# A change to a kernel

A Trainium2 kernel in raw Bass. Each change is traced through the code before it is run; then its result is given, and at the end why.

## The inputs

From the reference program:

~~~python
kernel_name = 'mk_decoder_preln_d2_seqx_r8_778fd9'
~~~

The reference program's inputs, by name, type and shape:

~~~text
x: float32 [128, 64, 128]
ctx_1024: float32 [128, 64, 128]
mask_Bx1xS2_bk0: bool [128, 1, 64]
L0_attn_wq: float32 [128, 128]
L0_attn_bq: float32 [128]
L0_attn_wk: float32 [64, 128]
L0_attn_bk: float32 [64]
L0_attn_wv: float32 [64, 128]
L0_attn_bv: float32 [64]
L0_attn_wo: float32 [128, 128]
L0_attn_bo: float32 [128]
L0_attn_ln_g: float32 [128]
L0_attn_ln_b: float32 [128]
L0_xattn_Wq: float32 [128, 128]
L0_xattn_bq: float32 [128]
L0_xattn_Wk: float32 [128, 128]
L0_xattn_bk: float32 [128]
L0_xattn_Wv: float32 [128, 128]
L0_xattn_bv: float32 [128]
L0_xattn_We: float32 [128, 256]
L0_xattn_be: float32 [128]
L0_ffn_gamma: float32 [128]
L0_ffn_beta: float32 [128]
L0_ffn_w_q: float32 [2048, 128]
L0_ffn_keys: float32 [8, 32, 2, 128]
L0_ffn_key_in: float32 [1024, 128]
L0_ffn_key_out: float32 [1024, 128]
L1_attn_q_w: float32 [128, 128]
L1_attn_q_b: float32 [128]
L1_attn_k_w: float32 [128, 128]
L1_attn_k_b: float32 [128]
L1_attn_v_w: float32 [128, 128]
L1_attn_v_b: float32 [128]
L1_attn_o_w: float32 [128, 128]
L1_attn_o_b: float32 [128]
L1_xattn_W_out: float32 [128, 128]
L1_xattn_scale: float32 []
L1_xattn_log_C: float32 []
L1_ffn_router_w: float32 [128, 8]
L1_ffn_up_w: float32 [8, 128, 512]
L1_ffn_down_w: float32 [8, 512, 128]
~~~

## The kernel

This version passes the check below. Parts that the changes do not touch are left out, as marked.

~~~python
from contextlib import ExitStack
import numpy as np
import concourse.bass as bass
from concourse import mybir
P = 128
SEQ = 64
HEADS = 16
DH = P // HEADS
PAIRS = HEADS // 2
SETS = 2
PER_SET = HEADS // SETS
PARTS = 3
# ... lines 13 to 16 left out
NKEY = 32
BLOCK = 32
PH = 8
TOPK = 8
NEXP = NKEY * NKEY
CHUNKS = NEXP // P
# ... lines 23 to 47 left out
        self.t, self.u, self.pair = t, u, pair
    def now(self, base=0):
        return self.t + (base + 1)
    def before(self, n, base=0):
        return self.t + (base + 1 - n)
# ... lines 53 to 58 left out
def need(eng, sem, value):
    if isinstance(value, int) and value <= 0:
        return
    eng.wait_ge(sem, value)
def tile_col(block, T):
    return block.rearrange("p (t o) -> p t o", o=1)[:, T.t, :]
def staggered(nc, eng, tiles, segments, unrolled=0):
    lag = max(l for l, _ in segments)
    peel = max(lag + 2 + lag % 2, unrolled)
    for s in range(peel):
        for l, seg in segments:
            if s >= l:
                seg(Tile(s - l, (s - l) % 2, (s - l) // 2))
    with nc.Fori(peel // 2, tiles // 2, engines=[eng.engine]) as i:
        for u in range(2):
            for l, seg in segments:
                seg(Tile(2 * i + (u - l), (u - l) % 2, i + (u - l) // 2))
    for s in range(tiles, tiles + lag):
        for l, seg in segments:
            if s - l < tiles:
                seg(Tile(s - l, (s - l) % 2, (s - l) // 2))
def build(nc, x, ctxT, ctx, mask, consts, rows, cols, wq0, wk0, wv0, wo0, xWq, xWk, xWvT, xWeT, wqk, keysT, key_inT,
          key_out, wq1, wk1, wv1, wo1, wout, scal, router, up, down, out):
    NT = x.shape[0] // P
    NG = NT // GROUP
    with ExitStack() as es:
        def sb(name, shape, dt=F32):
            return es.enter_context(nc.sbuf_tensor(name, shape, dt))
        def sem(name):
            return es.enter_context(nc.semaphore(name))
# ... lines 89 to 99 left out
        Mk = sb("Mk", [P, 2 * PH * NKEY])
# ... lines 101 to 128 left out
        ident = C("ident")
        WORK = 19200
        work_space = ExitStack()
        w8 = work_space.enter_context(nc.sbuf_tensor("w8", [P, 2 * NEXP], F32))
# ... lines 133 to 139 left out
        kin = w8[:, 0:NEXP]
        kout = w8[:, 1024:2048].rearrange("p (c d) -> p c d", c=CHUNKS)
        top = [0]
        def carve(n):
            a = top[0]
            top[0] += n
            assert top[0] <= WORK, top[0]
            return work[:, a:a + n]
# ... lines 148 to 170 left out
        rqk = carve(2 * PH * P).rearrange("p (n d) -> p n d", n=2 * PH)
        rkey = carve(2 * PH * NKEY).rearrange("p (n d) -> p n d", n=2 * PH)
# ... lines 173 to 192 left out
        NS = PH * NKEY
        BEST = 2 * PH * TOPK
# ... lines 195 to 198 left out
        DIFF = carve(2 * (BEST + 2 * NS)).rearrange("p (u n) -> p u n", u=2)
        EX = carve(2 * (BEST + 5 * NS)).rearrange("p (u n) -> p u n", u=2)
        V8 = carve(2 * BEST).rearrange("p (u n k) -> p u n k", u=2, k=TOPK)
        CD = carve(PH * PAIRED).rearrange("p (h n) -> p h n", h=PH)
        T8 = carve(2 * PH * TOPK).rearrange("p (u h k) -> p u h k", u=2, k=TOPK)
# ... lines 204 to 218 stand in the diff
        def keys_diff(u):
            return DIFF[:, u, BEST:].rearrange("p (s h k) -> p s h k", s=2, h=PH)
        def keys_of(u):
            return EX[:, u, BEST:BEST + 2 * NS].rearrange("p (s h k) -> p s h k", s=2, h=PH)
        def best_of(u):
            return EX[:, u, 0:BEST].rearrange("p (s h k) -> p s h k", s=2, h=PH)
        def terms_of(u):
            return EX[:, u, BEST + NS:BEST + 5 * NS].rearrange("p (n h k) -> p n h k", n=4, h=PH)
        WIDE_Y, REST, DEEP_X = 1, 2, 3
        FAR = 2.0 ** 100
        NEXT_BELOW = 1.0 - 2.0 ** -24
        chosen_terms = XY[:, 2:6].rearrange("p n h k -> p (n h) k")
# ... lines 231 to 237 stand in the diff
        RING = 2
        SLOTS = 4
        STEPS = 2 * MOE
        AHEAD = 4
# ... lines 242 to 260 left out
        h_up = sb("h_up", [P, RING, 2, WIDE], F32R)
        w_low, d_low = sb("w_low", [P, MOE, HID], F32R), sb("d_low", [P, MOE, HC, P], F32R)
        h_low = sb("h_low", [P, RING, 2, WIDE], F32R)
        assert RING * 2 * WIDE == after_aTg
        sb("routing_work", [P, lg_end - after_aTg])
        a_up, a_low = sb("a_up", [P, 2, WIDE], F32R), sb("a_low", [P, 2, WIDE], F32R)
        gT = sb("gates_turned", [P, 2, WIDE])
        prod, acc, GB = sb("weighted", [P, WIDE]), sb("summed", [P, 2, WIDE]), sb("gates_spread", [P, SLOTS, WIDE])
        assert lg_end + (7 + SLOTS) * WIDE >= attn_end
        w_up, d_up = sb("w_up", [P, MOE, HID], F32R), sb("d_up", [P, MOE, HC, P], F32R)
        assert lg_end + 4 * WIDE + 2 * MOE * HID + (5 + SLOTS) * WIDE <= WORK
        gate_rows = nc.dram_tensor("gate_rows", [NT // QUAD, MOE, WIDE], F32).ap()
        ps = es.enter_context(nc.psum_tensor("ps", [P, 8, 512], F32))
        def bank(b, a, n=P):
            return ps[:, b, a:a + n]
        psS = ps[:, 0:2, :].rearrange("p b (n k) -> p (b n) k", k=SEQ)
        psPT = ps[:, 2:4, :]
        psST = ps[:, 0:2, :]
# ... lines 279 to 285 left out
        psOh = ps[:, 7, 0:PAIRS * 2 * (DH + 1)].rearrange("p (i b d) -> p i b d", i=PAIRS, b=2)
        def group_bank(b, n=P):
            return ps[:, b, 0:GROUP * n].rearrange("p (t d) -> p t d", t=GROUP)
        psE, psVT, psSx, psVx, psAx, psXT, psXO = (group_bank(0), group_bank(1), group_bank(2, SEQ), group_bank(3), group_bank(4),
                                                   group_bank(5), group_bank(6))
        psAg, psYg = [group_bank(4), group_bank(5)], [group_bank(6), group_bank(7)]
        psRg = [group_bank(6, MOE), group_bank(7, MOE)]
        psBN = group_bank(7)
        psTurn, psRoute = group_bank(6), group_bank(6, MOE)
# ... lines 295 to 301 stand in the diff
        psD = [bank(4 + n, 0, WIDE) for n in range(2)]
        gates_of = t64[:, 0:8, :].rearrange("p n t -> p (n t)")[:, 0:2 * QUAD * MOE].rearrange("p (u t n) -> p u t n", u=2, t=QUAD)
        psGT = ps[0:MOE, 7, 0:WIDE]
        psB = bank(7, 0, WIDE).rearrange("p (t d) -> p t d", t=QUAD)
        cTv = cT[:, :].rearrange("p (t b q) -> p t b q", b=2, q=SEQ)
        cTt = cT[:, :].rearrange("p (t d) -> p t d", d=P)
        xTt = xT_all.rearrange("p (t d) -> p t d", d=P)
        cT_quad = cT[:, :].rearrange("p (t d) -> p t d", d=WIDE)
        xs_quad = xs[:, :, :].rearrange("p (s t) d -> p s t d", t=QUAD)
        xs_g, o_g, xT_g, cT_g = by_group(xs), by_group(o_all), by_group(xTt), by_group(cTt)
# ... lines 312 to 322 left out
        phase = sem("phase_ready")
# ... lines 324 to 347 left out
        cand_ready, cand_seen, far_ready, rest_ready, terms_ready = (
            sem("candidates_ready"), sem("candidates_seen"), sem("far_ready"), sem("rest_ready"), sem("terms_ready"))
        rank_seen, keys_turned = sem("rank_seen"), sem("keys_turned")
        less_second, in2_ready, top_ready, hot_ready = (
            sem("less_second"), sem("in_top2_ready"), sem("top_ready"), sem("one_hot_ready"))
# ... lines 353 to 360 stand in the diff
        up_done, hid_ready, h_up_ready, h_split, down_done = (
            sem("up_done"), sem("hidden_ready"), sem("hidden_up_ready"), sem("hidden_split"), sem("down_done"))
        gb_in = [sem(f"gates_spread{n}_in") for n in range(SLOTS)]
        prod_ready, acc_done, back_done, out_ready = sem("prod_ready"), sem("acc_done"), sem("back_done"), sem("out_ready")
        PHASE = dict(attn0=1, norm0=2, out0=3, cross0=4, memory=5, attn1=6, cross1=7, routing=8, experts=9)
# ... lines 366 to 374 left out
        def _(sp):
# ... lines 376 to 390 left out
            for n in range(X_PARTS):
                part = slice(n * NT // X_PARTS, (n + 1) * NT // X_PARTS)
                sp.dma_start(xs[:, part, :], xv[:, part, :]).then_inc(x_in[n], 16)
            for dst, src in loads:
                sp.dma_start(dst, src).then_inc(loaded, 16)
            sp.dma_start(cT[:, :], ctxT).then_inc(ctx_loaded, 16)
            sp.wait_ge(phase, PHASE["norm0"])
            sp.dma_start(kin, key_inT).then_inc(tables, 16)
# ... lines 399 to 404 stand in the diff
            sp.wait_ge(phase, PHASE["cross1"])
            ctx_v, ctxT_v = ctx.rearrange("(t p) d -> t p d", p=P), ctxT.rearrange("p (t c) -> t p c", c=P)
            def ctx_load(T):
                need(sp, vb_ready, T.before(2, ATTN["cross1"]))
                sp.dma_start(ctile[:, T.u, :], ctx_v[T.t]).then_inc(ctx_in[T.u], 16)
            def keys_load(T):
                need(sp, sT_done, T.before(2))
                sp.dma_start(ctx_keys[:, T.u, :], ctxT_v[T.t]).then_inc(keys_in[T.u], 16)
            staggered(nc, sp, NT, [(0, ctx_load), (0, keys_load)])
            ov = out.rearrange("(t p) d -> p t d", p=P)
            def keep_gate_rows(T):
                sp.wait_ge(gT_ready, T.now())
                sp.dma_start(gate_rows[T.t], gT[0:MOE, T.u, :]).then_inc(rows_out, 16)
            def spread_gates(T):
                sp.wait_ge(rows_out, T.step(16, 16))
                for e in range(MOE):
                    need(sp, prod_ready, T.step(MOE, e + 1 - SLOTS))
                    sp.dma_start(GB[:, e % SLOTS, :], gate_rows[T.t, e].unsqueeze(0).to_broadcast([P, WIDE])).then_inc(gb_in[e % SLOTS], 16)
            def store(T):
                sp.wait_ge(out_ready, T.now())
                sp.dma_start(ov.rearrange("p (s t) d -> p s t d", t=QUAD)[:, T.t], xs_quad[:, T.t]).then_inc(stored, 16)
            staggered(nc, sp, NT // QUAD, [(0, keep_gate_rows), (0, spread_gates), (2, store)])
            sp.wait_ge(stored, 16 * (NT // QUAD))
        @block.gpsimd
        def _(pool):
# ... lines 430 to 437 left out
            pool.tensor_tensor(part_rows, ident[:, 0:PARTS], ident[:, SEQ:SEQ + PARTS], ALU.add)
            pool.tensor_copy(bias_parts[:, 0], R("bv0")).then_inc(bias_step, 1)
            pool.wait_ge(bias_step, 1)
            pool.tensor_tensor(bias_rest[:, 0], R("bv0"), bias_parts[:, 0], ALU.subtract).then_inc(bias_step, 1)
# ... lines 442 to 444 left out
            pool.tensor_tensor(bias_rest[:, 1], bias_rest[:, 0], bias_parts[:, 1], ALU.subtract).then_inc(bias_step, 1)
# ... lines 446 to 451 left out
            pool.tensor_tensor(bias_rest[:, 0], bias_rest[:, 0], bias_rest[:, 2], ALU.add).then_inc(bias_step, 1)
            pool.wait_ge(bias_step, 6)
            pool.tensor_tensor(bias_b[:, :], bias_b[:, :], bias_rest[:, 0], ALU.add).then_inc(bias_ready, 1)
# ... lines 455 to 464 left out
            def add_output_bias(T):
                pool.wait_ge(xn_ready, T.now(NORM["attn0"]))
                pool.tensor_tensor(xs[:, T.t, :], xs[:, T.t, :], R("bo0"), ALU.add).then_inc(x_biased, 1)
            pool.wait_ge(phase, PHASE["attn0"])
            staggered(nc, pool, NT, [(0, spread(ATTN["attn0"])), (0, add_output_bias)])
# ... lines 470 to 472 left out
            def moments(T):
# ... lines 474 to 481 left out
                pool.tensor_tensor(total, st[:, :, 1], st[:, :, 4], ALU.add)
                pool.tensor_tensor(apart, st[:, :, 1], st[:, :, 4], ALU.subtract)
                pool.tensor_tensor(square, st[:, :, 2], st[:, :, 5], ALU.add).then_inc(moment_step, 1)
# ... lines 485 to 487 left out
                pool.tensor_scalar(square, square, 1.0 / P, EPS, ALU.mult, ALU.add).then_inc(moment_step, 1)
# ... lines 489 to 491 left out
                pool.tensor_tensor(square, square, apart, ALU.add).then_inc(moment_step, 1)
# ... lines 493 to 499 left out
            staggered(nc, pool, NG, [(0, moments)])
            pool.wait_ge(phase, PHASE["memory"])
            def candidates(T):
# ... lines 503 to 506 left out
                pool.tensor_tensor(CD[:, :, 0:TOP2 * TOPK].rearrange("p h (i j) -> p h i j", i=TOP2),
                                   x[:, :, 0:TOP2].unsqueeze(3).to_broadcast([P, PH, TOP2, TOPK]),
                                   y.unsqueeze(2).to_broadcast([P, PH, TOP2, TOPK]), ALU.mult)
                pool.tensor_tensor(CD[:, :, TOP2 * TOPK:].rearrange("p h (i j) -> p h i j", i=DEEP),
                                   x[:, :, TOP2:].unsqueeze(3).to_broadcast([P, PH, DEEP, TOP2]),
                                   y[:, :, 0:TOP2].unsqueeze(2).to_broadcast([P, PH, DEEP, TOP2]), ALU.mult).then_inc(cand_ready, 1)
            def terms(T):
                u = T.u
# ... lines 515 to 530 stand in the diff
                pool.tensor_tensor(deep, rest, second[:, 1], ALU.mult).then_inc(terms_ready, 1)
# ... lines 532 to 539 stand in the diff
            def ctx_values(T):
                u = T.u
                pool.wait_ge(ctx_in[u], T.pair * 16 + 16)
                need(pool, pv_done, T.before(2, ATTN["cross1"]))
                need(pool, w_split, T.before(LATER + 1))
# ... lines 545 to 557 left out
            def lower_weights(T):
# ... lines 559 to 562 left out
                pool.tensor_tensor(w_low_parts[:, T.t], up_parts[:, T.t], w_up_parts[:, T.t], ALU.subtract)
                pool.tensor_tensor(d_low_parts[:, T.t], down_parts[:, T.t], d_up_parts[:, T.t], ALU.subtract).then_inc(w_split, 1)
            staggered(nc, pool, NT, [(0, ctx_values), (LATER, lower_weights)])
        @block.scalar
        def _(act):
            act.wait_ge(loaded, 16 * N_LOADS)
            act.activation(sc[:, 2:3], sc[:, 1:2], ACT.Exp).then_inc(bound_ready, 1)
            act.activation(maskq_b[:, :], C("mask_q"), ACT.Copy)
            act.activation(maskk_b[:, :, :].rearrange("p g c -> p (g c)"), C("mask_k"), ACT.Copy).then_inc(masks_ready, 1)
            act.wait_ge(folds_done, 1)
            act.activation(small[:, A1, :], bank(0, 0), ACT.Copy)
            act.activation(small[:, A2, :], bank(0, P), ACT.Copy)
            act.activation(sc[:, 30:31], bank(5, 0, 1), ACT.Copy)
            act.activation(Mk[:, :], ps[:, 1, :], ACT.Copy).then_inc(folds_ready, 1)
# ... lines 577 to 579 left out
            def copy_aT(base, projected, projected_base):
                def seg(T):
                    act.wait_ge(aT_raw, T.now(base))
                    need(act, projected, T.before(2, projected_base))
                    act.activation(aT[:, T.u, :], psA, ACT.Copy).then_inc(aT_ready, 1)
# ... lines 585 to 590 left out
            def copy_probsT(base, half):
                def seg(T):
# ... lines 593 to 595 left out
                    act.activation(PT[:, T.u, half * 512:half * 512 + 512], psPT[:, half, :], ACT.Copy).then_inc(turned_ready, 1)
# ... lines 597 to 611 left out
            def copy_v(base):
                def seg(T):
                    act.wait_ge(v_done, T.now(base))
                    need(act, pv_done, T.before(2, base))
                    for h in range(2):
                        part = slice(SEQ * h, SEQ * h + SEQ)
                        ins = act.activation(VBp[part, T.u, :, :, h, 0:DH], psV[part, :].rearrange("p (b i d) -> p b i d", b=2, i=PAIRS), ACT.Copy)
# ... lines 619 to 628 left out
            def copy_oT(base):
                def seg(T):
                    act.wait_ge(oT_done, T.now(base))
                    need(act, y_done, T.before(2, PROJ["cross1"]))
                    act.activation(OT[:, T.u, :], psOT, ACT.Copy).then_inc(oT_ready, 1)
# ... lines 634 to 636 left out
            act.wait_ge(phase, PHASE["attn0"])
            b0 = ATTN["attn0"]
            staggered(nc, act, NT, [(6, copy_probsT(b0, 1)), (5, exps(b0)), (2, copy_aT(NORM["attn0"], v_done, b0)), (0, scaled_rows),
# ... lines 640 to 647 left out
            staggered(nc, act, NG, [(0, squares)])
# ... lines 649 to 653 left out
            staggered(nc, act, NG, [(1, copy_ints)])
            deviations(5)
            act.wait_ge(phase, PHASE["cross0"])
            def copy_xnT(T):
                act.wait_ge(aT_raw, T.now(NORM["cross0"]))
                need(act, e_done, T.before(2))
                act.activation(aTg[:, T.u], psAx, ACT.Copy).then_inc(aT_ready, 1)
# ... lines 661 to 668 left out
            def x_exps(T):
# ... lines 670 to 672 left out
                act.activation(Vt[:, u], psVx, ACT.Copy).then_inc(v_ready, 1)
# ... lines 674 to 680 left out
            def copy_pT(T):
                act.wait_ge(pT_raw, T.now())
                need(act, xo_done, T.before(2))
                act.activation(PBT[:, T.u], psXT, ACT.Copy).then_inc(pT_ready, 1)
# ... lines 685 to 691 left out
            def keep_xT(T):
                act.wait_ge(bn_raw, T.now())
                act.activation(xT_g[:, T.t], psBN, ACT.Copy).then_inc(bn_ready, 1)
            staggered(nc, act, NG, [(1, copy_xnT), (3, copy_pT), (2, x_exps), (1, entangle), (6, keep_xT), (5, normed_rows)])
# ... lines 696 to 698 left out
            act.activation(KI.rearrange("p (j i) -> p i j", j=NKEY), kin.rearrange("p (i j) -> p i j", j=NKEY), ACT.Copy).then_inc(keys_turned, 1)
            deviations(6, 1)
            act.wait_ge(phase, PHASE["memory"])
            def normed(T):
                need(act, sim_done, T.before(2))
                act.activation(xb[:, T.u, :], xTt[:, T.t, :], ACT.Identity, scale=sc[:, 13:14], bias=sc[:, 14:15])\
                    .then_inc(xb_ready, 1)
            def key_exps(T):
# ... lines 707 to 709 left out
                act.activation(EX[:, T.u, 0:BEST + 2 * NS], DIFF[:, T.u], ACT.Exp).then_inc(ex_ready, 1)
            def exps_before_gelu(T):
                if T.u == 1:
                    key_exps(T)
            def exps_after_gelu(T):
                if T.u == 0:
                    key_exps(T)
            def best_one_hot(T):
                act.wait_ge(d_ready, T.now())
                need(act, scaled_ready, T.before(2))
                act.activation(hots[:, :, T.u], keys_diff(T.u), ACT.Relu, scale=FAR, bias=1.0).then_inc(top_ready, 1)
            def scaled_one_hots(T):
                u = T.u
                act.wait_ge(hot_ready, T.now())
                act.wait_ge(rz_ready, T.now())
                need(act, sides_ready, T.before(1))
                for h in range(PH):
                    ins = act.activation(one_hot_sides[:, :, :, h, :], one_hots_of(u)[:, :, :, h, :], ACT.Copy, scale=RZ[:, u, h:h + 1])
                ins.then_inc(scaled_ready, 1)
            def above_floor(T):
                u = T.u
                act.wait_ge(floor_ready, T.now())
                act.wait_ge(terms_ready, T.now())
                need(act, xy_ready, T.before(1))
                for h in range(PH):
# ... lines 735 to 744 stand in the diff
            b1 = ATTN["attn1"]
            staggered(nc, act, NT, [(3, copy_probsT(b1, 1)), (0, copy_aT(NORM["attn1"], v_done, b1)), (5, turned_output), (2, exps(b1)),
                                    (0, copy_k("attn1")), (0, copy_q("attn1")), (1, copy_v(b1)), (2, copy_probsT(b1, 0))])
            deviations(8)
            act.wait_ge(experts_in, 32)
            for e in range(0, MOE, 2):
                act.activation(w_up[:, e:e + 2].rearrange("p e h -> p (e h)"), up_w[:, e:e + 2].rearrange("p e h -> p (e h)"), ACT.Copy)
            for e in range(0, MOE, 2):
                ins = act.activation(d_up[:, e:e + 2].rearrange("p e c d -> p (e c d)"),
                                     down_w[:, e:e + 2].rearrange("p e c d -> p (e c d)"), ACT.Copy)
            ins.then_inc(w_step, 1)
            act.wait_ge(phase, PHASE["cross1"])
# ... lines 757 to 765 left out
            staggered(nc, act, NT, [(2, tanhs), (4, copy_oT(OUTT["cross1"])), (2, bounded_exps)])
            deviations(9)
            act.wait_ge(phase, PHASE["routing"])
            def keep_aT(g, bank):
                act.wait_ge(aT_raw, NORM["routing"] + g + 1)
                act.activation(cT_g[:, g], bank, ACT.Copy).then_inc(aT_ready, 1)
# ... lines 772 to 782 left out
            def upper_half(T, k):
# ... lines 784 to 786 left out
                act.activation(h_up[:, n], hid[n], ACT.Copy).then_inc(h_up_ready, 1)
# ... lines 788 to 798 left out
            staggered(nc, act, NT // QUAD, [(0, of(gelu, 0)), (0, of(upper_half, 0)), (0, between)], unrolled=BESIDE + 1)
        @block.tensor
        def _(pe):
# ... lines 802 to 806 left out
            for n in range(2 * PH):
# ... lines 808 to 812 left out
            def transposed(base, banks):
                def seg(T):
                    pe.wait_ge(xn_ready, T.now(base))
                    need(pe, aT_ready, T.before(len(banks), base))
                    for t in range(GROUP):
                        ins = pe.transpose(banks[T.u % len(banks)][:, t, :], xng[:, T.u, t, :], ident)
                    ins.then_inc(aT_raw, 1)
                return seg
            def transposed_beside_q(name, nbase):
                base = ATTN[name]
                def seg(T):
# ... lines 824 to 827 left out
                    pe.transpose(psA, xn[:, T.u, :], ident).then_inc(aT_raw, 1)
# ... lines 829 to 884 left out
            def scoresT(base):
                def seg(T):
                    u = T.u
                    pe.wait_ge(keys_in[u], T.pair * 16 + 16)
# ... lines 889 to 935 left out
            def outputT(base, nbase):
                def seg(T):
                    pe.wait_ge(o_ready, T.now(base))
                    if base == ATTN["cross1"]:
                        need(pe, oT_ready, T.before(1, OUTT["cross1"]))
                        pe.sem_inc(pe_seen, 1)
                        for b in range(2):
                            for h in range(2):
                                side = slice(SEQ * h, SEQ * h + SEQ)
                                ins = pe.matmul(psOT[side, SEQ * b:SEQ * b + SEQ], O[side, T.u, 0, SEQ * b:SEQ * b + SEQ], ident[side, side],
                                                start=True, stop=True)
                    else:
                        need(pe, oT_ready, T.before(1, OUTT["attn1"]))
                        pe.wait_ge(kc_ready, T.ahead(4, base, NT))
                        ins = pe.transpose(psOT1, O[:, T.u, 0], ident)
# ... lines 951 to 963 left out
            pe.wait_ge(phase, PHASE["attn0"])
            pe.wait_ge(bias_ready, 1)
            n0 = NORM["attn0"]
            staggered(nc, pe, NT, [(0, transposed_beside_q("attn0", n0)), (2, project_v("attn0", n0, small[:, WV0, :], bias_b)),
                                   (1, project_q("attn0", n0, wq0_s)), (4, values_of_pairs(b0)), (3, probsT(b0, 0)),
                                   (0, project_k("attn0", n0, wk0_s)), (3, probsT(b0, 1)), (1, scores(b0, False))])
            pe.wait_ge(phase, PHASE["out0"])
# ... lines 971 to 976 left out
            staggered(nc, pe, NG, [(1, transposed(NORM["out0"], psAg)), (2, project_ints)])
            pe.wait_ge(phase, PHASE["cross0"])
# ... lines 979 to 986 left out
            def x_scores(T):
# ... lines 988 to 997 left out
                for t in range(GROUP):
                    ins = pe.transpose(psVx[:, t, :], VT[:, u, t, :], ident)
                ins.then_inc(v_raw, 1)
            def x_probsT(T):
                pe.wait_ge(p_ready, T.now())
                need(pe, pT_ready, T.before(1))
                for t in range(GROUP):
                    ins = pe.transpose(psXT[:, t, :], PB[:, T.u, t, :], ident)
# ... lines 1006 to 1013 left out
            def turn_rows_bn(T):
                pe.wait_ge(bn_xn, T.now())
                need(pe, bn_ready, T.before(1))
                for t in range(GROUP):
                    ins = pe.transpose(psBN[:, t, :], yg[:, T.u, t, :], ident)
                ins.then_inc(bn_raw, 1)
            staggered(nc, pe, NG, [(2, x_scores), (1, transposed(NORM["cross0"], [psAx])), (6, turn_rows_bn), (3, x_probsT), (1, entangled),
                                   (3, x_values)])
            pe.wait_ge(phase, PHASE["memory"])
            pe.wait_ge(tables, 16 * (1 + P // NKEY))
            pe.wait_ge(keys_turned, 1)
            def key_scores(T):
                pe.wait_ge(xb_ready, T.now())
                need(pe, d_ready, T.before(1))
                need(pe, back_ready, T.before(5))
# ... lines 1029 to 1036 stand in the diff
                pe.wait_ge(sides_ready, T.now())
                need(pe, back_ready, T.before(1))
                pe.sem_inc(pe_seen, 1)
                for n in range(BLOCK):
                    for g in range(P // BLOCK):
# ... lines 1042 to 1060 stand in the diff
            staggered(nc, pe, NT, [
                (7, out_project(oT_ready, OUTT["attn1"], PROJ["attn1"], lambda u: OT[:, u, :], small[:, WO1, :], (vb_ready, 4, b1))),
                (4, values_of_pairs(b1)), (2, project_v("attn1", n1, small[:, WV1, :], None)), (3, probsT(b1, 0)), (5, outputT(b1, n1)),
                (0, transposed_beside_q("attn1", n1)), (3, probsT(b1, 1)), (1, scores(b1, True)), (0, project_k("attn1", n1, wk1_s[:, :])),
                (0, project_q("attn1", n1, wq1_s[:, :]))])
            b2 = ATTN["cross1"]
            pe.wait_ge(phase, PHASE["cross1"])
            n2 = NORM["cross1"]
            def place_q(T):
                pe.wait_ge(xn_ready, T.now(n2))
                need(pe, aT_ready, T.before(1, n2))
                pe.transpose(psXQ, xn[:, T.u, :], ident).then_inc(aT_raw, 1)
            staggered(nc, pe, NT, [
                (5, out_project(oT_ready, OUTT["cross1"], PROJ["cross1"], lambda u: OT[:, u, :], small[:, WOUT, :])), (3, values_of_heads(b2)),
                (0, place_q), (1, scoresT(b2)), (3, outputT(b2, n2))])
            pe.wait_ge(phase, PHASE["routing"])
            def turn_rows(g, bank):
                pe.wait_ge(xn_ready, NORM["routing"] + g + 1)
                for t in range(GROUP):
                    ins = pe.transpose(bank[:, t, :], cT_g[:, g, t, :], ident)
# ... lines 1081 to 1117 left out
            def turn_gates(T):
# ... lines 1119 to 1121 left out
                for t in range(QUAD):
                    ins = pe.transpose(psGT[:, t * P:t * P + P], gates_of[:, T.u, t, :], ident)
# ... lines 1124 to 1136 left out
            def back(T):
# ... lines 1138 to 1140 left out
                for t in range(QUAD):
                    ins = pe.transpose(psB[:, t, :], acc[:, T.u, t * P:t * P + P], ident)
# ... lines 1143 to 1162 left out
            staggered(nc, pe, NT // QUAD, [(1, ups(0)), (2, downs(STEPS - 2)), (1, ups(1)), (2, downs(STEPS - 1)), (1, turn_first), (0, turn_later),
                                           (1, between(2, 10)), (2, back), (1, between(10, STEPS))])
        @block.vector
        def _(dve):
            seen = [0]
            def rsqrt(dst, src, width=NT):
                seen[0] += 1
                dve.tensor_scalar(t64[:, 0, 0:width], src, EPS, None, ALU.add).then_inc(var_ready, 1)
# ... lines 1171 to 1276 left out
            dve.sem_inc(phase, 1)
            def quantised_rows(T):
# ... lines 1279 to 1281 left out
                dve.tensor_scalar(xn[:, u, :], xn[:, u, :], MAGIC, -MAGIC, ALU.add, ALU.add).then_inc(xn_step, 1)
# ... lines 1283 to 1314 left out
            def less_maxima(base, g):
                def seg(T):
# ... lines 1317 to 1319 left out
                    dve.tensor_tensor(set_of(PQ, T.u, g), psS[:, heads, :],
                                      mx[:, T.u, heads].unsqueeze(2).to_broadcast([P, PER_SET, SEQ]), ALU.subtract).then_inc(less_max, 1)
# ... lines 1322 to 1342 left out
            def add_output(T):
                dve.wait_ge(y_done, T.now(PROJ["cross1"]))
                dve.tensor_tensor(xs[:, T.t, :], psXY, xs[:, T.t, :], ALU.add).then_inc(y_used, 1)
            def biased_output(T):
                need(dve, res_ready, T.before(2))
                dve.wait_ge(y_done, T.now(PROJ["attn1"]))
                dve.tensor_tensor(ytmp[:, T.u, :], psY, R("bo1"), ALU.add).then_inc(y_used, 1)
            def add_biased(T):
                dve.wait_ge(y_used, T.now(PROJ["attn1"]))
                dve.tensor_tensor(xs[:, T.t, :], xs[:, T.t, :], ytmp[:, T.u, :], ALU.add).then_inc(res_ready, 1)
# ... lines 1353 to 1365 left out
            dve.sem_inc(phase, 1)
# ... lines 1367 to 1388 left out
            dve.sem_inc(phase, 1)
            quant_g, back_g = group_cols(s_in[:, 0, :]), group_cols(s_in[:, 1, :])
            def quantised_output(T):
                u = T.u
                need(dve, aT_raw, T.before(2, NORM["out0"]))
                for t in range(GROUP):
                    ins = dve.tensor_scalar(xng[:, u, t, :], o_g[:, T.t, t, :], quant_g[:, T.t, t:t + 1], MAGIC, ALU.mult, ALU.add)
                ins.then_inc(xn_ready, 1)
            def scaled_projection(T):
                dve.wait_ge(y_done, T.now(PROJ["out0"]))
                for t in range(GROUP):
                    ins = dve.scalar_tensor_tensor(out=xs_g[:, T.t, t, :], in0=psYg[T.u][:, t, :], scalar=back_g[:, T.t, t:t + 1],
                                                   in1=xs_g[:, T.t, t, :], op0=ALU.mult, op1=ALU.add)
# ... lines 1402 to 1408 left out
            staggered(nc, dve, NG, [(0, quantised_output), (2, scaled_projection), (3, stats_of_added)])
# ... lines 1410 to 1413 left out
            dve.sem_inc(phase, 1)
            def x_maxima(T):
# ... lines 1416 to 1420 left out
                dve.tensor_tensor(SX[:, u], psSx, xden[:, 0, u, :].unsqueeze(2).to_broadcast([P, GROUP, SEQ]), ALU.subtract)\
                    .then_inc(nmx_ready, 1)
            def x_sums(T):
                u = T.u
                dve.wait_ge(p_ready, T.now())
                dve.tensor_reduce(xden[:, 1, u, :], PB[:, u], X, ALU.add).then_inc(rden_ready, 1)
                dve.wait_ge(rden_ready, T.now())
                dve.reciprocal(xden[:, 2, u, :], xden[:, 1, u, :]).then_inc(xrec_ready, 1)
            def add_cross(T):
# ... lines 1430 to 1432 left out
                for t in range(GROUP):
                    ins = dve.scalar_tensor_tensor(out=xs_g[:, T.t, t, :], in0=psXO[:, t, :], scalar=xden[:, 2, u, t:t + 1],
                                                   in1=xs_g[:, T.t, t, :], op0=ALU.mult, op1=ALU.add)
# ... lines 1436 to 1444 left out
            staggered(nc, dve, NG, [(2, x_maxima), (7, feature_stats), (3, x_sums), (4, add_cross), (0, normed_groups(NORM["cross0"]))])
# ... lines 1446 to 1453 left out
            dve.tensor_tensor(sc[:, 14:15], K("beta"), sc[:, 29:30], ALU.subtract)
            dve.drain()
            dve.sem_inc(phase, 1)
            sim = psSim.rearrange("p (n k) -> p n k", k=NKEY)
            def top_keys(T):
# ... lines 1459 to 1461 left out
                for n in range(2 * PH):
                    ins = dve.max(V8[:, T.u, n, :], sim[:, n, :])
                ins.then_inc(v8_ready, 1)
            def less_best(T):
# ... lines 1466 to 1469 left out
                dve.tensor_tensor(keys_diff(u), sim.rearrange("p (s h) k -> p s h k", s=2), top.to_broadcast([P, 2, PH, NKEY]),
                                  ALU.subtract).then_inc(d_ready, 1)
            def best_less(T):
# ... lines 1473 to 1476 left out
                dve.tensor_tensor(best_diff(u), best, best[:, :, :, 0:1].to_broadcast([P, 2, PH, TOPK]), ALU.subtract)\
                    .then_inc(best_less_ready, 1)
            def top_pairs(T):
# ... lines 1480 to 1482 left out
                for h in range(PH):
                    ins = dve.max(T8[:, T.u, h, :], CD[:, h, :])
                ins.then_inc(t8_ready, 1)
            def pair_floors(T):
# ... lines 1487 to 1489 left out
            def pair_sums(T):
                need(dve, rz_ready, T.before(2))
                dve.wait_ge(t8_ready, T.now())
                dve.tensor_reduce(Z[:, T.u, :], T8[:, T.u], X, ALU.add).then_inc(z_ready, 1)
            def pair_shares(T):
                need(dve, scaled_ready, T.before(2))
                dve.wait_ge(z_ready, T.now())
                dve.reciprocal(RZ[:, T.u, :], Z[:, T.u, :]).then_inc(rz_ready, 1)
            def chosen(T):
# ... lines 1499 to 1503 left out
            def turn_sides(T):
                dve.wait_ge(xy_ready, T.now())
                dve.wait_ge(scaled_ready, T.now())
                need(dve, spread_done, T.before(2))
                dve.transpose(XT[:, T.u], x_side)
# ... lines 1509 to 1521 stand in the diff
            def stats_with_memory(T):
# ... lines 1523 to 1530 stand in the diff
            bias_columns("bq1", "bk1")
            dve.drain()
            dve.sem_inc(phase, 1)
            b1 = ATTN["attn1"]
            staggered(nc, dve, NT, [(0, normed_beside_spread(NORM["attn1"])), (5, head_sums(b1)), (8, add_biased), (5, normalised(b1, OUTT["attn1"])),
# ... lines 1536 to 1541 left out
            dve.sem_inc(phase, 1)
# ... lines 1543 to 1562 left out
            staggered(nc, dve, NT, [(0, normed_rows(NORM["cross1"])), (1, spread_queries), (5, add_output), (5, stats_of_sum), (3, normalised_heads)])
            row_moments()
            rsqrt(rs[:, :], var)
            dve.sem_inc(phase, 1)
            def normed_in_place(g):
                for t in range(GROUP):
                    ins = dve.tensor_scalar(cT_g[:, g, t, :], xs_g[:, g, t, :], mean_g[:, g, t:t + 1], rs_g[:, g, t:t + 1],
                                            ALU.subtract, ALU.mult)
# ... lines 1571 to 1577 left out
            def less_largest(tiles):
                n = tiles.stop - tiles.start
                dve.drain()
                dve.tensor_tensor(le[:, tiles], lg[:, tiles], l8[:, tiles, 0:1].to_broadcast([P, n, MOE]), ALU.subtract).then_inc(lg_less_max, 1)
                dve.tensor_tensor(lw[:, tiles], lg[:, tiles], l8[:, tiles, MOE_K - 1:MOE_K].to_broadcast([P, n, MOE]), ALU.is_ge)
            def shares(n, tiles):
# ... lines 1584 to 1588 left out
                dve.tensor_reduce(lz[:, 0, tiles], lw[:, tiles], X, ALU.add)
# ... lines 1590 to 1594 left out
            def halves(T):
# ... lines 1596 to 1600 left out
                dve.tensor_tensor(a_low[:, u, :], cT_quad[:, T.t, :], a_up[:, u, :].bitcast(F32), ALU.subtract).then_inc(a_split, 1)
# ... lines 1602 to 1631 left out
            def lower_half(T, k):
# ... lines 1633 to 1635 left out
                dve.tensor_tensor(h_low[:, n], hid[n], h_up[:, n].bitcast(F32), ALU.subtract).then_inc(h_split, 1)
            def added(T, e):
# ... lines 1638 to 1641 left out
                else:
                    dve.tensor_tensor(acc[:, T.u, :], acc[:, T.u, :], prod[:, :], ALU.add).then_inc(acc_done, 1)
# ... lines 1644 to 1661 left out
            def add_experts(T):
                dve.wait_ge(back_done, T.now())
                dve.tensor_tensor(xs_quad[:, T.t], xs_quad[:, T.t], psB, ALU.add).then_inc(out_ready, 1)
# ... lines 1665 to 1740 left out
~~~

## The check

Each version is built for the chip and then run in the instruction-level simulator with its race detector on. The run must end, and the outputs must be finite and agree with the reference within bounds. A version can fail by a data race, a semaphore race, a deadlock, NaN or inf, wrong values, a read of memory that it has not written, or a refusal by the build. The simulator fills memory that was never written with NaN and refuses most reads of bytes that still belong to an earlier tile.

## Change 1, to the kernel above

~~~diff
--- before.py
+++ after.py
@@ -204,15 +204,16 @@
         Z = carve(2 * PH).rearrange("p (u h) -> p u h", u=2)
         FLOOR = carve(2 * PH).rearrange("p (u h) -> p u h", u=2)
         RZ = carve(2 * PH).rearrange("p (u h) -> p u h", u=2)
-        hots = carve(3 * 2 * NS).rearrange("p (r s h k) -> p s r h k", r=3, s=2, h=PH)
-        IN2 = hots[:, :, 2]
+        hots = carve(4 * 2 * NS).rearrange("p (r s h k) -> p s r h k", r=4, s=2, h=PH)
+        IN2 = [hots[:, :, 2 + u] for u in range(2)]
         KI = carve(NEXP)
         sides = carve(8 * NS)
         XY = sides.rearrange("p (k n h) -> p n h k", n=8, h=PH)
         XT = carve(2 * NEXP).rearrange("p (u k t) -> p u k t", u=2, k=NKEY)
         YT = carve(2 * NEXP).rearrange("p (u k t) -> p u k t", u=2, k=NKEY)
         WT = carve(NEXP)
-        HT = carve(2 * NEXP).rearrange("p (u c d) -> p u c d", u=2, c=CHUNKS)
+        HT = carve(2 * NEXP).rearrange("p (u n) -> p u n", u=2)
+        XH = carve(2 * P).rearrange("p (u d) -> p u d", u=2)
         HG = w8[:, 0:NEXP].rearrange("p (c d) -> p c d", c=CHUNKS)
         def best_diff(u):
             return DIFF[:, u, 0:BEST].rearrange("p (s h k) -> p s h k", s=2, h=PH)
@@ -231,7 +232,7 @@
         one_hot_sides = sides.rearrange("p (k a r h) -> p a r h k", a=4, r=2, h=PH)[:, 0:4:3]
         x_side, y_side = [sides.rearrange("p (k a n) -> p k a n", k=NKEY, a=4)[:, :, a:4:2] for a in range(2)]
         def one_hots_of(u):
-            return hots[:, :, u:3:2 - u]
+            return hots[:, :, u:4:2]
         HC = HID // P
         QUAD = 4
         WIDE = QUAD * P
@@ -295,7 +296,7 @@
         psW = ps[:, 0:2, :].rearrange("p q (k t) -> p q k t", k=NKEY)
         psABOVE = ps[:, 2:4, :].rearrange("p q (n h k) -> p (q n) h k", n=2, h=PH)
         psG = ps[:, 4:6, :].rearrange("p b (c d) -> p (b c) d", d=P)
-        psH = ps[:, 6:8, :].rearrange("p b (c d) -> p (b c) d", d=P)
+        psH = ps[:, 6:8, :]
         psM = bank(4, 0)
         psSim = ps[:, 0, :]
         psU = [ps[:, 2 * n:2 * n + 2, :] for n in range(RING)]
@@ -353,8 +354,9 @@
         scaled_ready, best_less_ready = sem("scaled_one_hots_ready"), sem("best_less_ready")
         share_ready, xy_ready, sides_ready, spread_done, back_ready, back_turned = (
             sem("share_ready"), sem("xy_ready"), sem("sides_ready"), sem("spread_done"), sem("back_ready"), sem("back_turned"))
-        h_done, h_ready, hg_ready, m_done = sem("h_done"), sem("h_ready"), sem("hg_ready"), sem("m_done")
+        h_done, h_ready, gated_ready, hg_ready, m_done = sem("h_done"), sem("h_ready"), sem("gated_ready"), sem("hg_ready"), sem("m_done")
         y_used_x, y_used_m = sem("xout_used"), sem("memory_used")
+        raw_in = [sem("raw_tile0_in"), sem("raw_tile1_in")]
         lg_done, lg_ready, lg_less_max, le_ready = sem("lg_done"), sem("lg_ready"), sem("lg_less_max"), sem("le_ready")
         a_step, a_split, w_step, w_split = sem("a_step"), sem("a_split"), sem("w_step"), sem("w_split")
         g_turned, gT_ready, g_ready, rows_out = sem("gates_turned_done"), sem("gates_turned_ready"), sem("gates_taken"), sem("gate_rows_out")
@@ -399,6 +401,11 @@
             for j in range(P // NKEY):
                 sp.dma_start(kout[NKEY * j:NKEY * j + NKEY], key_out.rearrange("(a c j) d -> j a c d", a=NKEY, c=CHUNKS)[j])\
                     .then_inc(tables, 16)
+            sp.wait_ge(phase, PHASE["memory"])
+            def raw_tile(T):
+                need(sp, h_done, T.before(2))
+                sp.dma_start(XH[:, T.u, :], xTt[:, T.t, :]).then_inc(raw_in[T.u], 16)
+            staggered(nc, sp, NT, [(0, raw_tile)])
             sp.wait_ge(phase, PHASE["attn1"])
             sp.dma_start(up_w, up.rearrange("e p h -> p e h")).then_inc(experts_in, 16)
             sp.dma_start(down_w, down.rearrange("e (c p) d -> p e c d", p=P)).then_inc(experts_in, 16)
@@ -515,16 +522,15 @@
                 x, y = keys_of(u)[:, 0], keys_of(u)[:, 1]
                 second = best_of(u)[:, :, :, 1:2].to_broadcast([P, 2, PH, NKEY])
                 rest, deep, wide = [terms_of(u)[:, n] for n in (REST, DEEP_X, WIDE_Y)]
-                need(pool, hot_ready, T.before(1))
-                need(pool, scaled_ready, T.before(1))
-                pool.tensor_tensor(IN2, keys_of(u), second, ALU.subtract).then_inc(less_second, 1)
+                need(pool, scaled_ready, T.before(2))
+                pool.tensor_tensor(IN2[u], keys_of(u), second, ALU.subtract).then_inc(less_second, 1)
                 pool.tensor_tensor(wide, y, second[:, 0], ALU.mult)
                 pool.wait_ge(less_second, T.now())
                 pool.sem_inc(rank_seen, 1)
-                pool.tensor_scalar(IN2, IN2, 0.0, None, ALU.is_ge).then_inc(in2_ready, 1)
+                pool.tensor_scalar(IN2[u], IN2[u], 0.0, None, ALU.is_ge).then_inc(in2_ready, 1)
                 pool.wait_ge(in2_ready, T.now())
                 pool.sem_inc(rank_seen, 1)
-                pool.tensor_scalar(rest, IN2[:, 0], -1.0, 1.0, ALU.mult, ALU.add).then_inc(far_ready, 1)
+                pool.tensor_scalar(rest, IN2[u][:, 0], -1.0, 1.0, ALU.mult, ALU.add).then_inc(far_ready, 1)
                 pool.wait_ge(far_ready, T.now())
                 pool.tensor_tensor(rest, rest, x, ALU.mult).then_inc(rest_ready, 1)
                 pool.wait_ge(rest_ready, T.now())
@@ -532,8 +538,13 @@
             def second_one_hot(T):
                 pool.wait_ge(far_ready, T.now())
                 pool.wait_ge(top_ready, T.now())
-                pool.tensor_tensor(IN2, IN2, hots[:, :, T.u], ALU.subtract).then_inc(hot_ready, 1)
-            staggered(nc, pool, NT, [(0, candidates), (1, second_one_hot), (0, terms)])
+                pool.tensor_tensor(IN2[T.u], IN2[T.u], hots[:, :, T.u], ALU.subtract).then_inc(hot_ready, 1)
+            def gated(T):
+                u = T.u
+                pool.wait_ge(h_ready, T.now())
+                pool.wait_ge(back_ready, T.now())
+                pool.tensor_tensor(HT[:, u], WT, HT[:, u], ALU.mult).then_inc(gated_ready, 1)
+            staggered(nc, pool, NT, [(0, candidates), (1, second_one_hot), (0, terms), (3, gated)])
             pool.wait_ge(phase, PHASE["attn1"])
             staggered(nc, pool, NT, [(0, spread(ATTN["attn1"]))])
             pool.wait_ge(phase, PHASE["cross1"])
@@ -735,10 +746,14 @@
                     ins = act.activation(psABOVE[:, :, h, :], terms_of(u)[:, :, h, :], ACT.Relu, scale=FAR, bias=FLOOR[:, u, h:h + 1])
                 ins.then_inc(share_ready, 1)
             def hidden(T):
-                need(act, hg_ready, T.before(2))
+                need(act, back_turned, T.before(2))
                 act.wait_ge(h_done, T.now())
-                act.activation(HT[:, T.u], psH, ACT.Gelu).then_inc(h_ready, 1)
-            staggered(nc, act, NT, [(0, normed), (2, exps_before_gelu), (5, hidden), (2, exps_after_gelu), (2, best_one_hot), (3, above_floor),
+                act.activation(HT[:, T.u].rearrange("p (b n) -> p b n", b=2), psH, ACT.Gelu).then_inc(h_ready, 1)
+            def copy_gated(T):
+                act.wait_ge(back_turned, T.now())
+                need(act, m_done, T.before(1))
+                act.activation(HG, psG, ACT.Copy).then_inc(hg_ready, 1)
+            staggered(nc, act, NT, [(0, normed), (6, copy_gated), (2, exps_before_gelu), (5, hidden), (2, exps_after_gelu), (2, best_one_hot), (3, above_floor),
                                     (3, scaled_one_hots)])
             deviations(7)
             act.wait_ge(phase, PHASE["attn1"])
@@ -1029,8 +1044,9 @@
                 pe.matmul(psSim, xb[:, T.u, :], Mk[:, :], start=True, stop=True).then_inc(sim_done, 1)
             def hidden(T):
                 need(pe, h_ready, T.before(1))
-                for c in range(CHUNKS):
-                    ins = pe.matmul(psH[:, c, :], KI[:, c * P:c * P + P], xTt[:, T.t, :], start=True, stop=True)
+                pe.wait_ge(raw_in[T.u], T.pair * 16 + 16)
+                for b in range(2):
+                    ins = pe.matmul(psH[:, b, :], XH[:, T.u, :], KI[:, b * WIDE:b * WIDE + WIDE], start=True, stop=True)
                 ins.then_inc(h_done, 1)
             def spread_heads(T):
                 pe.wait_ge(d_ready, T.ahead(4, 0, NT))
@@ -1042,19 +1058,19 @@
                         rows = slice(BLOCK * g, BLOCK * g + BLOCK)
                         ins = pe.matmul(psW[rows, n // 16, :, n % 16], XT[rows, T.u, :, n], YT[rows, T.u, :, n], start=True, stop=True)
                 ins.then_inc(spread_done, 1)
-            def turn_weights(T):
-                pe.wait_ge(back_ready, T.now())
+            def turn_gated(T):
+                pe.wait_ge(gated_ready, T.now())
                 need(pe, hg_ready, T.before(1))
                 need(pe, y_used_m, T.before(1))
                 for c in range(CHUNKS):
-                    ins = pe.transpose(psG[:, c, :], WT[:, c * P:c * P + P], ident)
+                    ins = pe.transpose(psG[:, c, :], HT[:, T.u, c * P:c * P + P], ident)
                 ins.then_inc(back_turned, 1)
             def mixed(T):
                 pe.wait_ge(hg_ready, T.now())
                 for c in range(CHUNKS):
                     ins = pe.matmul(psM, HG[:, c, :], kout[:, c, :], start=c == 0, stop=c == CHUNKS - 1)
                 ins.then_inc(m_done, 1)
-            staggered(nc, pe, NT, [(6, mixed), (0, key_scores), (4, hidden), (5, turn_weights), (4, spread_heads)])
+            staggered(nc, pe, NT, [(7, mixed), (0, key_scores), (4, hidden), (6, turn_gated), (4, spread_heads)])
             b1 = ATTN["attn1"]
             pe.wait_ge(phase, PHASE["attn1"])
             n1 = NORM["attn1"]
@@ -1509,13 +1525,8 @@
                 dve.transpose(YT[:, T.u], y_side).then_inc(sides_ready, 1)
             def turn_back(T):
                 dve.wait_ge(spread_done, T.now())
-                need(dve, back_turned, T.before(1))
+                need(dve, gated_ready, T.before(1))
                 dve.transpose(WT, psW.rearrange("p q k t -> p k q t")).then_inc(back_ready, 1)
-            def gated(T):
-                dve.wait_ge(h_ready, T.now())
-                dve.wait_ge(back_turned, T.now())
-                need(dve, m_done, T.before(1))
-                dve.tensor_tensor(HG, psG, HT[:, T.u], ALU.mult).then_inc(hg_ready, 1)
             def add_memory(T):
                 dve.wait_ge(m_done, T.now())
                 dve.tensor_tensor(xs[:, T.t, :], psM, xs[:, T.t, :], ALU.add).then_inc(y_used_m, 1)
@@ -1523,8 +1534,8 @@
                 dve.wait_ge(y_used_m, T.now())
                 dve.sem_inc(x_seen, 1)
                 dve.bn_stats(st_all[:, T.t, :], xs[:, T.t, :])
-            staggered(nc, dve, NT, [(2, top_pairs), (0, top_keys), (2, pair_floors), (2, pair_sums), (7, stats_with_memory), (0, less_best), (3, chosen), (5, gated),
-                                    (3, turn_sides), (4, turn_back), (5, add_memory), (2, pair_shares), (0, best_less)])
+            staggered(nc, dve, NT, [(2, top_pairs), (0, top_keys), (2, pair_floors), (2, pair_sums), (8, stats_with_memory), (0, less_best), (3, chosen),
+                                    (3, turn_sides), (4, turn_back), (6, add_memory), (2, pair_shares), (0, best_less)])
             row_moments()
             rsqrt(rs[:, :], var)
             blank_values("vones_pairs")
~~~

### Trace

1. The hunks in order:
 - `hots` goes from 3 to 4 roles and `IN2` becomes one slot per u. `HT` is flattened to [P, 2, 1024], and `XH` (2 x 128 columns) is carved.
 - `one_hots_of` uses `u:4:2`.
 - `psH` becomes banks 6 and 7 as [P, 2, 512].
 - New semaphores are `gated_ready` and `raw_in[2]`.
 - SP gains `raw_tile`, a copy of `xTt` into `XH`.
 - Pool `terms` and `second_one_hot` use `IN2[u]`. Pool gains `gated` at lag 3.
 - ACT `hidden` changes its wait, and `copy_gated` is added at lag 6.
 - PE `hidden` swaps its operands, `turn_weights` becomes `turn_gated` at lag 6, and `mixed` moves to lag 7.
 - DVE loses `gated`. `turn_back` changes its wait, `add_memory` moves to lag 6 and the stats to lag 8.

2. One-hot slots. With r = 4, the slice `u:4:2` picks roles 0 and 2 for u=0, and 1 and 3 for u=1. `IN2[u]` is role 2+u, and `hots[:, :, T.u]` is role u. Both lie in the slice. Does dropping the `hot_ready` wait expose `IN2[u]`? The rewrite at tile t waits for `scaled_ready` >= t-1, so `scaled_one_hots(t-2)` has finished reading that slot. It had itself waited for `hot_ready` of t-2. This closes.

3. Space. The carve grows by 512 + 256 = 768 columns. The full sum depends on carves and possible resets in lines left out, so no total can be formed against `WORK` = 19200.

4. `XH`. `raw_tile(T)` needs `h_done` >= t-1, so the matmuls of tile t-2 have left slot u. Tile 0 waits for `raw_in[0]` >= 16, tile 1 for `raw_in[1]` >= 16, and tile 2 for `raw_in[0]` >= 32. Could two increments mix on one semaphore? The next copy on that semaphore follows `h_done` of its predecessor, which followed the full 16. The Trainium skill's page on DMA asks for one semaphore per in-flight slot, and that is met.

5. Product shape. `XH[:, u, :]` is stationary [128 features, 128 tokens], and `KI` supplies 512 moving columns. The output is [128 tokens, 512], exactly one 2 KiB bank, which the PSUM page permits. Column n of `HT` is expert n in `KI` order. `WT` used the same order when its 128-column pieces were turned to face the old `psH[:, c, :]`. Values therefore agree: multiply first, then turn.

6. Buffers around the gate. Pool `gated` reads only SBUF, which is legal. `WT` is rewritten by `turn_back(t)` after `gated_ready` >= t, so tile t-1 has been consumed. `HT[u]` is rewritten after `back_turned` >= t-1, so tile t-2 has been turned. `HG` is rewritten after `m_done` >= t. `psG` is rewritten after `hg_ready` >= t and `y_used_m` >= t, which also covers `psM` in bank 4. Data ordering holds.

7. Progress. `staggered` emits each slot's segments in list order, including in the peeled part. The PE list gives slot s: `mixed(s-7)`, `key_scores(s)`, `hidden(s-4)`, `turn_gated(s-6)`, `spread_heads(s-4)`. The ACT list gives slot s: `normed(s)`, `copy_gated(s-6)`, `exps_before_gelu(s-2)`, `hidden(s-5)`, and so on. Does the new ACT wait stand in front of something PE needs first?

8. Early slots by hand.
 - PE slot 4 runs `hidden(0)` with wait value 0, skipped by `need`.
 - PE slot 5 runs `hidden(1)`, waiting for `h_ready` >= 1. ACT slot 5 runs `hidden(0)`, which has no `copy_gated` ahead of it because 5 < 6. `h_done` is 1, so `h_ready` reaches 1 and PE continues to `h_done` = 2.
 - PE slot 6 reaches `hidden(2)`. Its line is `need(pe, h_ready, T.before(1))`, and `before(1)` is 2 + (0 + 1 - 1) = 2. It needs ACT `hidden(0)` and `hidden(1)`.
 - ACT `hidden(1)` is at lag 5, so it sits in ACT slot 6. Ahead of it in that slot is `copy_gated(0)`, whose first line is `act.wait_ge(back_turned, T.now())`, value 1.
 - `back_turned` is incremented only by PE `turn_gated`. `turn_gated(0)` is in PE slot 6, listed after `hidden(2)`.

9. Is there another way out? `h_ready` has one incrementer, ACT `hidden`, and stands at 1. `back_turned` has one incrementer and stands at 0. Each engine executes its own stream, so a blocked wait holds what follows. Neither the loop nor a different peel changes this: PE peels max(7 + 2 + 1, 0) = 10 slots and ACT peels 8, so slot 6 is straight code on both. The cycle is PE `hidden(2)` -> ACT `hidden(1)` -> ACT `copy_gated(0)` -> PE `turn_gated(0)` -> PE `hidden(2)`.

10. The old order had no such cycle: ACT `hidden(1)` in slot 6 needed only `h_done` and `hg_ready`, and the `psG` consumer was on DVE. The remaining lag shift is harmless alone: DVE `add_memory(0)` in slot 6 needs PE `mixed(0)` at the head of slot 7, and its suppliers do not need that DVE instruction.

11. Forecast. The data hand-offs and the arithmetic close. The wait cycle at slot 6 of the memory phase is certain on every schedule, because it follows from program order on two engines. The space question in step 3 stays open but has no printed evidence behind it. The run should stop with PE waiting for `h_ready` >= 2 and ACT waiting for `back_turned` >= 1.

Verdict before the run: it deadlocks (chance of passing: 3 in 100).

### Result

The version deadlocked.

~~~text
DeadlockException: Deadlock detected!
simulate(): machine quiescent with 7 timeline(s) still parked — deadlock:
  Core 0: ACT waits for PE, PE waits for ACT.
  The program has branches, so an instruction said to be still to come may never run.
  Core 0: ACT is stuck at I-2082 (Activation, kernel.py:755): back_turned (Sem216) is 0 and must be >= 1. PE I-4900 (Matmult, kernel.py:1066) would add 1, but comes 10 instructions after I-4889, where PE is stuck; 11 more instructions would add to it.
  Core 0: PE is stuck at I-4889 (EventSemaphore, just before kernel.py:1049): h_ready (Sem218) is 1 and must be >= 2. ACT I-2084 (Activation, kernel.py:751) would add 1, but comes 1 instruction after I-2082, where ACT is stuck; 8 more instructions would add to it.
  Core 0: PL is stuck at I-807 (EventSemaphore, just before kernel.py:514): ex_ready (Sem193) is 4 and must be >= 5. ACT I-2088 (Activation, kernel.py:721) would add 1, but comes 4 instructions after I-2082, where ACT is stuck; 5 more instructions would add to it.
  Core 0: DVE is stuck at I-11805 (EventSemaphore, just before kernel.py:1500): candidates_ready (Sem198) is 4 and must be >= 5. PL I-809 (TensorTensor, kernel.py:517) would add 1, but comes 2 instructions after I-807, where PL is stuck; 3 more instructions would add to it.
  Core 0: SP is stuck at I-14088 (FusedRegOps, just before kernel.py:407): h_done (Sem217) is 2 and must be >= 3. PE I-4891 (Matmult, kernel.py:1049) would add 1, but comes 2 instructions after I-4889, where PE is stuck; 9 more instructions would add to it.
~~~

## Trying a fix

Steps 8 and 9 found it: ACT at `back_turned` 0 of 1 is `copy_gated(0)`, listed ahead of `hidden(1)`, while PE at `h_ready` 1 of 2 is `hidden(2)`, listed ahead of `turn_gated(0)`. One repair is to let ACT `hidden(1)` run first; reordering ACT's list keeps every lag and wait.

~~~diff
--- before.py
+++ after.py
@@ -754,5 +754,5 @@
                 need(act, m_done, T.before(1))
                 act.activation(HG, psG, ACT.Copy).then_inc(hg_ready, 1)
-            staggered(nc, act, NT, [(0, normed), (6, copy_gated), (2, exps_before_gelu), (5, hidden), (2, exps_after_gelu), (2, best_one_hot), (3, above_floor),
+            staggered(nc, act, NT, [(0, normed), (2, exps_before_gelu), (5, hidden), (6, copy_gated), (2, exps_after_gelu), (2, best_one_hot), (3, above_floor),
                                     (3, scaled_one_hots)])
             deviations(7)
~~~

In ACT slot s, `hidden(s-5)` now needs only `turn_gated(s-7)` from PE slot s-1, and it frees PE `hidden(s-4)`, so `turn_gated(s-6)` follows and feeds `copy_gated(s-6)`. The Pool and DVE suppliers of that turn need ACT only through slot s-1. The exponentials behind the copy feed later work. Buffer waits are unchanged. The risk left is a left-out wait, or a race or wrong values that the deadlock hid; it looks small. Chance of passing: 87 in 100.

The patched version passed the check.

The pass confirms that moving `copy_gated` behind ACT `hidden` cures the deadlock, in the simulator only; the patched version was not run on a chip. It adds no wait and keeps the change whole. The forecast's "needs only `turn_gated(s-7)`" is false: ACT `hidden(s-5)` also waits for `h_done` of its own tile, from the same PE slot. Its claim about Pool and DVE suppliers rests partly on left-out lines. Listing `turn_gated` ahead of PE `hidden` is another place to mend.

## Why change 1 failed

The rule comes from the code and the message: `staggered` emits a slot's segments in list order, and a blocked wait holds the rest of its engine's stream. Before the change ACT had no wait on `back_turned` itself, and the consumer of `psG` was on DVE. A chip would hang too, since by the Trainium skill's overview each engine has its own instruction stream and they meet only through semaphores, and its page on hangs lists unsatisfiable waits as a cause.

The trace in hindsight. The forecast was right. Steps 8 and 9 decided it, and the message names the same pair and the same values. The peels of 10 and 8 slots recount correctly. One slip is in step 10: "needed only `h_done` and `hg_ready`". For tile 1 the old `T.before(2)` gives 0, so `need` emits no `hg_ready` wait; only `h_done` >= 2 remained. The conclusion stands. Step 3 rested on left-out carves. The patched version keeps the same buffers and arithmetic, so its pass settles the space doubt and supports steps 2 and 4 to 6 in the simulator.

To carry over. When a stage moves to another engine inside a staggered pipeline, write out the first slots where the new segment and its suppliers appear on each engine, in list order. Follow each wait to the increment that meets it and to the waits ahead of that increment, and check that no such chain, over two engines or more, comes back to its start.
